# A change to a kernel

A Trainium2 kernel in Tile. Each change is traced through the code before it is run; then its result is given, and at the end why.

## The inputs

From the reference program:

~~~python
kernel_name = 'mk_rec_standalone_d1_rec_5a0562'
def setup_inputs(seed: int = 0):
    np.random.seed(seed)
    _w = jnp.asarray
    def _rec_inputs():
        import jax
        import jax.numpy as jnp
        _rk = jax.random.key(seed)
        r_x = -0.000520686 + 1.00062 * jax.random.normal(jax.random.fold_in(_rk, 1), (1024, 64, 16), jnp.float32)
        return r_x
    r_x = _rec_inputs()
    def _L0_rec_setup():
        import jax, jax.numpy as jnp
        import numpy as np
        B, F, E = (2048, 64, 16)
        CROSS = [128, 128, 128]
        def _cin_forward(x, Ws, bs, fc_w, fc_b, split_half=True):
            x0 = x
            h = x
            xs = []
            n = len(Ws)
            for i in range(n):
                z = jnp.einsum('bfe,bge->bfge', x0, h)
                Bn, f0, fh, e = z.shape
                z = z.reshape(Bn, f0 * fh, e)
                y = jnp.einsum('oc,bce->boe', Ws[i], z) + bs[i][None, :, None]
                if split_half and i != n - 1:
                    half = y.shape[1] // 2
                    x_i, h = (y[:, :half, :], y[:, half:, :])
                else:
                    x_i, h = (y, y)
                xs.append(x_i)
            pooled = jnp.sum(jnp.concatenate(xs, axis=1), axis=2)
            return pooled @ fc_w.T + fc_b
        key = jax.random.key(seed)
        ks = jax.random.split(key, 16)
        x = jax.random.normal(ks[0], (B, F, E), dtype=jnp.float32)
        prev = F
        ws, bs = ([], [])
        fc_in = 0
        for i, out_ch in enumerate(CROSS):
            in_ch = F * prev
            s = 1.0 / np.sqrt(in_ch)
            ws.append(jax.random.uniform(ks[1 + 2 * i], (out_ch, in_ch), jnp.float32, -s, s))
            bs.append(jax.random.uniform(ks[2 + 2 * i], (out_ch,), jnp.float32, -s, s))
            if i != len(CROSS) - 1:
                out_ch //= 2
            prev = out_ch
            fc_in += prev
        sfc = 1.0 / np.sqrt(fc_in)
        fc_w = jax.random.uniform(ks[10], (1, fc_in), jnp.float32, -sfc, sfc)
        fc_b = jax.random.uniform(ks[11], (1,), jnp.float32, -sfc, sfc)
        return {'x': x, 'W0': ws[0], 'b0': bs[0], 'W1': ws[1], 'b1': bs[1], 'W2': ws[2], 'b2': bs[2], 'fc_w': fc_w, 'fc_b': fc_b}
    _L0_rec_all = _L0_rec_setup()
    _L0_rec_in = {k: v for k, v in _L0_rec_all.items() if k in ('W0', 'b0', 'W1', 'b1', 'W2', 'b2', 'fc_w', 'fc_b', )}
    del _L0_rec_all
    return {
        "r_x": r_x,
        "L0_rec_W0": _L0_rec_in["W0"],
        "L0_rec_b0": _L0_rec_in["b0"],
        "L0_rec_W1": _L0_rec_in["W1"],
        "L0_rec_b1": _L0_rec_in["b1"],
        "L0_rec_W2": _L0_rec_in["W2"],
        "L0_rec_b2": _L0_rec_in["b2"],
        "L0_rec_fc_w": _L0_rec_in["fc_w"],
        "L0_rec_fc_b": _L0_rec_in["fc_b"],
    }
~~~

## The kernel

This version passes the check below.

~~~python
from contextlib import ExitStack
import concourse.bass as bass
import concourse.tile as tile
from concourse import mybir
from concourse._compat import with_exitstack
F32 = mybir.dt.float32
AF = mybir.ActivationFunctionType
ALU = mybir.AluOpType
AX = mybir.AxisListType
F = 64
E = 16
B = 1024
CB = 32
N = CB * E
H2 = N // 2
CUT = 24
NCH = B // CB
NI = 4
NJ = 4
NT = NI * NJ
XR = 128 + NI
EXT = 96
HEAD = [2, 3, 0, 1]
NF = len(HEAD)
KEPT = HEAD[-2:]
NV = 260
QS = 16.0
NZ = 14
SPAN = 31
NPAIR = NCH // 2 - 3
GROUPS = [(j, i) for j in range(2) for i in range(NI)]
LATE = 4
FIRST = 7
LAST = 6
ROWS = {**{g: g for g in range(7)}, "plain": 7}
@with_exitstack
def cin_kernel(ctx, tc, xra, xrb, xrd, wh, w0r, w1h, w2t, wx1, wx0, vec, lin, out):
    nc = tc.nc
    ctx.enter_context(tc.manual_schedule())
    const = ctx.enter_context(tc.tile_pool(name="const", bufs=1))
    xp = ctx.enter_context(tc.tile_pool(name="xp", bufs=3))
    sp = ctx.enter_context(tc.tile_pool(name="sp", bufs=2))
    ps = ctx.enter_context(tc.tile_pool(name="ps", bufs=2, space=bass.MemoryType.PSUM))
    dr = ctx.enter_context(tc.tile_pool(name="dr", bufs=1, space=bass.MemoryType.DRAM))
    halves = [slice(0, F), slice(F, 128)]
    turns = {"acc": [0, 1, 2, 3], "set": [4, 5], "y": [6, 7]}
    def bank(name, where, shape=(128, N)):
        if isinstance(where, str):
            n = turns[where].pop(0)
            turns[where].append(n)
        else:
            n = where
        return ps.tile(list(shape), F32, tag=f"bank{n}", name=name, bufs=1)
    def is_turned(k):
        return int(k > 0 and k % 2 == 0)
    def const_tile(name, shape):
        return const.tile(shape, F32, tag=name, name=name)
    blocks = [const_tile(f"z{n}", [128, NI, N]) for n in range(NZ)]
    vacant, left = list(range(NZ)), {}
    def take(uses=1):
        n = vacant.pop(0)
        left[n] = uses
        return n
    def used(n, times=1):
        left[n] -= times
        assert left[n] >= 0
        if left[n] == 0:
            vacant.append(n)
    def flat(n):
        return blocks[n].rearrange("p i n -> p (i n)")
    vs = const_tile("vs", [128, NV])
    fc2, bh1, bh2 = vs[:, 0:1], vs[:, 1:2], vs[0:64, 2:3]
    fcb, fcr = vs[:, 3:4], vs[:, 68:196]
    misc = bank("misc", "acc")
    zeros = nc.const_aps.tensor(0.0, [128, 128])
    for n in (128,) * 5 + (96,):
        nc.tensor.matmul(misc[:, 0:n], zeros, zeros[:, 0:n], start=True, stop=True)
    shift = const_tile("shift", [128, 96])
    nc.gpsimd.memset(shift, 0.0)
    for base in (0, 64, -64):
        nc.gpsimd.affine_select(
            out=shift, in_=shift, compare_op=ALU.not_equal, fill=1.0, base=base,
            pattern=[[-1, 96]], channel_multiplier=1,
        )
    ones = const_tile("ones", [128, 2])
    nc.gpsimd.memset(ones, 0.0)
    nc.gpsimd.memset(ones[0:64, 0:1], 1.0)
    nc.gpsimd.memset(ones[64:128, 1:2], 1.0)
    w_all = const_tile("w_all", [128, NT, 128])
    ws = const_tile("ws", [128, 4, 2 * NI, F])
    v1, v0, dh, dq, dqh = (const_tile(n, [128, F]) for n in ("v1", "v0", "dh", "dq", "dqh"))
    md2 = const_tile("md2", [128, 2, F])
    res = const_tile("res", [128, 128])
    snaps = [const_tile(f"snap{n}", [128, N]) for n in range(4)]
    uu = const_tile("uu", [128, 2, N])
    xas, xbs, xxs, xss, quads = {}, {}, {}, {}, {}
    def load_xa(c, at=slice(0, NI), queues=(nc.sync,)):
        if c not in xas or at.start == 0:
            xas[c] = xp.tile([128, NI, N], F32, tag="xa", name=f"xa_{c}")
        rows = 128 // len(queues)
        for n, queue in enumerate(queues):
            queue.dma_start(
                out=xas[c][rows * n : rows * (n + 1), at, :],
                in_=bass.AP(
                    tensor=xra.tensor, offset=c * XR * N + (at.start + rows * n) * N,
                    ap=[[N, rows], [1, (at.stop - at.start) * N]],
                ),
            )
    def quarter(c, j):
        xbs.setdefault(c, {})[j] = xp.tile([128, N], F32, tag="xb", name=f"xb_{c}_{j}", bufs=9)
        return xbs[c][j]
    def load_xb(c, *js):
        for j in js or range(NJ):
            nc.sync.dma_start(out=quarter(c, j), in_=xrb[c, :, j, :])
    def pair_tile(kept, name, k):
        if k not in kept:
            kept[k] = sp.tile([128, N], F32, tag=name, name=f"{name}_{k}")
        return kept[k]
    def load_xx(k):
        for n in range(2):
            nc.sync.dma_start(out=pair_tile(xxs, "xs", k)[halves[n]], in_=xra[2 * k + n, 0:F])
    def quarter_tile(g, m, tag):
        kept = quads.setdefault(g, {})
        kept[m] = sp.tile([128, N], F32, tag=tag, name=f"quad_{g}_{m}")
        return kept[m]
    def load_quarters(g, *parts, tags=("xx", "d")):
        for m in parts:
            nc.sync.dma_start(out=quarter_tile(g, m, tags[m // 2]), in_=xrd[ROWS[g], m])
    def load_turned(k):
        for n in range(2):
            nc.sync.dma_start(out=pair_tile(xss, "xs", k)[halves[1 - n]], in_=xra[2 * k + n, 0:F])
    def copy_x(c):
        k, x = c // 2, xas[c][:, 0, :]
        nc.scalar.copy(pair_tile(xxs, "xx", k)[halves[c % 2]], x[halves[c % 2]])
    def quad_bank(g, m):
        xbs["quad", g, m] = bank(f"quad_d_{g}_{m}", "y")
        nc.scalar.copy(xbs["quad", g, m], quads[g][m + 1])
    def quad_product(g, m):
        out = quads[g][2 + m // 2]
        nc.vector.tensor_tensor(out, xbs["quad", g, m], quads[g][m], ALU.mult)
    def quad_pair(when, g, m):
        at(when - 2.6, quad_bank, g, m)
        at(when, quad_product, g, m)
    def load_chunk(c):
        load_xa(c)
        load_xb(c)
    c0, c1, c2, c3 = HEAD
    w0b = take()
    w0t = blocks[w0b]
    w2b = [take(), take()]
    w2s = [flat(n) for n in w2b]
    w1b = take()
    w1s = flat(w1b)
    for i in range(NI):
        load_xa(c0, slice(i, i + 1), (nc.sync, nc.scalar) if i == 0 else (nc.sync,))
        nc.sync.dma_start(out=w0t[:, i, :], in_=wh if i == 0 else w0r[:, i - 1, :])
        if i == 0:
            load_xa(c1, slice(0, 1))
    load_xa(c1, slice(1, 4))
    nc.sync.dma_start(out=vs, in_=vec)
    w0s = [w0t[:, i, :].rearrange("p (j v g) -> p j v g", v=2, g=F) for i in range(NI)]
    xb_gps = [quarter("gps", n) for n in range(3)]
    for k in range(2):
        nc.sync.dma_start(out=w2s[k], in_=w2t[k])
    nc.sync.dma_start(out=w1s[:, 0 : 2 * N], in_=w1h[:, 0 : 2 * N])
    load_xa(c2)
    load_xb(c2, 0)
    nc.sync.dma_start(out=w1s[:, 2 * N :], in_=w1h[:, 2 * N :])
    load_xb(c2, 1, 2, 3)
    def shifted(c, j, tag):
        xbs.setdefault(c, {})[j] = bank(f"xp_{c}_{j}", tag)
    def shift_pair(c, js):
        for r, j in enumerate(js):
            for h in range(2):
                at = 4 * j + 3 + 16 * h
                nc.tensor.matmul(
                    xbs[c][j][halves[h]], shift[halves[r], at : at + F],
                    xas[c][halves[r], 0, :], start=True, stop=True,
                )
    w0p = bank("w0p", "set", (128, 2, NJ, F))
    for j, tag in ((1, "y"), (0, "acc"), (2, "set"), (3, "acc")):
        shifted(c0, j, tag)
    shift_pair(c0, (0, 1))
    shift_pair(c0, (2, 3))
    acc = const_tile("acc", [128, 2, NCH // 2, CB])
    hb = const_tile("hb", [128, NF // 2, N])
    accs, zs, ys = {}, {}, {}
    def new_acc(c, n=N, tag="acc"):
        accs[c] = bank(f"acc_{c}", tag, (128, n))
    def product(c, j, first=0, last=NI, engine=nc.vector, uses=1):
        if first == 0:
            zs[c, j] = take(uses)
        at = slice(first, last)
        engine.tensor_tensor(
            blocks[zs[c, j]][:, at, :], xas[c][:, at, :],
            xbs[c][j].unsqueeze(1).to_broadcast([128, last - first, N]), ALU.mult,
        )
    def half_contract(c, *js, last=None):
        for j in js:
            for i in range(NI):
                nc.tensor.matmul(
                    accs[c][halves[i % 2]], w_all[:, j * NI + i, 0:64], blocks[zs[c, j]][:, i, :],
                    start=(j == 0 and i < 2), stop=(j == last and i > 1),
                )
            used(zs[c, j])
    def half_contract_column(c, i, js):
        for j in js:
            for n in range(2):
                nc.tensor.matmul(
                    accs[c][halves[n]], w_all[:, j * NI + i, 0:64],
                    blocks[zs[c, j]][:, i, n * H2 : (n + 1) * H2],
                    start=(i == 0 and j == js[0]), stop=(i == NI - 1 and j == js[-1]),
                )
            if i == NI - 1:
                used(zs[c, j])
    def keep_h1(c):
        if c != c0:
            h, k = halves[c % 2], c // 2
            nc.scalar.activation(hb[h, k, :], accs[c][halves[0]], AF.Identity, bias=bh1[halves[0]])
            nc.scalar.copy(snaps[k][h], accs[c][halves[1]])
            return
        for n in range(2):
            nc.scalar.activation(
                hb[halves[c % 2], c // 2, n * H2 : (n + 1) * H2], accs[c][halves[n]],
                AF.Identity, bias=bh1[halves[n]],
            )
    def head_q_tile(k, j, i):
        t = j * NI + i
        for c in (2 * k, 2 * k + 1):
            nc.tensor.matmul(
                accs[c][halves[1 - c % 2]], w_all[:, t, 64:128], blocks[zs[c, j]][:, i, :],
                start=(t == 0), stop=False, skip_group_check=True,
            )
            used(zs[c, j])
    def factors(c):
        h, acc_c = halves[c % 2], accs[c]
        q = snaps[3][h]
        nc.scalar.activation(
            q, acc_c[64 - h.start : 128 - h.start], AF.Identity, scale=1.0 / QS
        )
        if c in HEAD:
            nc.vector.tensor_tensor(acc_c[h], acc_c[h], hb[h, c // 2, :], ALU.add)
            nc.vector.tensor_tensor(uu[h, 0, :], acc_c[h], q, ALU.mult)
            return
        nc.vector.scalar_tensor_tensor(uu[h, 0, :], acc_c[h], bh1[h], q, ALU.add, ALU.mult)
    def x_v0x(k, to=1):
        nc.vector.scalar_tensor_tensor(
            uu[:, to, :], ys[k], cx, (xss if k > 2 else xxs)[k], ALU.add, ALU.mult
        )
    def sums(k, rows=slice(0, 128), of=slice(0, 2), half=slice(0, CB), at=None):
        nc.vector.tensor_reduce(
            acc[rows, of, k, half],
            uu[rows, of if at is None else at, E * half.start : E * half.stop].rearrange("p k (b e) -> p k b e", e=E),
            AX.X,
            ALU.add,
        )
    def h1_weights(i):
        nc.vector.tensor_tensor(
            w_all[:, i:NT:NI, 0:64], w0s[i][:, :, 0, :], w0p[:, i % 2], ALU.add
        )
    def on_chip(c, j, n):
        nc.scalar.copy(xb_gps[n], xbs[c][j])
        xbs[c][j] = xb_gps[n]
    new_acc(c0, H2)
    shifted(c1, 0, "acc")
    shifted(c1, 3, "y")
    shift_pair(c1, (0, 3))
    nc.scalar.copy(w0p[:, 0], w0s[0][:, :, 1, :])
    h1_weights(0)
    on_chip(c0, 1, 0)
    for i in range(NI):
        for j in (0, 2, 3):
            product(c0, j, i, i + 1)
        product(c0, 1, i, i + 1, engine=nc.gpsimd)
        for n in ((1,), (2, 3), (), ())[i]:
            nc.scalar.copy(w0p[:, n % 2], w0s[n][:, :, 1, :])
            h1_weights(n)
        if i == 0:
            on_chip(c1, 3, 1)
        if i == 2:
            used(w0b)
            for j in (1, 2):
                shifted(c1, j, "y")
            shift_pair(c1, (1, 2))
            on_chip(c1, 2, 2)
        half_contract_column(c0, i, (1, 0, 2, 3) if i else (0, 2, 1, 3))
    new_acc(c1)
    load_xa(c3)
    load_xb(c3, 0, 3, 1, 2)
    fv2 = const_tile("fv2", [128, 32])
    nc.scalar.activation(fv2, fc2.to_broadcast([128, 32]), AF.Identity, scale=QS)
    keep_h1(c0)
    for j in (3, 2):
        product(c1, j, engine=nc.gpsimd)
    product(c1, 0, 0, 2)
    product(c1, 0, 2, 4)
    product(c1, 1)
    v2b = take()
    v2r = flat(v2b)[:, 0:1024].rearrange("p (n c) -> p n c", n=2)
    v2t = res[:, 0:F]
    for n in range(2):
        pv = bank(f"pv2_{n}", ("set", "y")[n])
        for k in range(4):
            nc.tensor.matmul(
                pv[32 * k : 32 * k + 32], fv2, w2s[n][:, k * 512 : (k + 1) * 512],
                start=True, stop=True,
                tile_position=(0, 32 * k),
            )
        nc.vector.transpose(v2r[:, n, :], pv)
        used(w2b[n])
        if n == 0:
            half_contract(c1, 0, 3)
    v2q = v2r.rearrange("p n (s r) -> p (n s) r", r=32)[:, :, 0]
    for h in range(2):
        at = slice(32 * h, 32 * h + 32)
        nc.vector.tensor_copy(v2t[halves[h], at], v2q[halves[h]])
        nc.scalar.copy(v2t[halves[1 - h], at], v2q[halves[h]])
    used(v2b)
    half_contract(c1, 1)
    mb = take()
    m_sb = blocks[mb]
    pms = [
        bank(f"pm_{m}", tag)
        for m, tag in enumerate(("acc", "set", "y", "y"))
    ]
    for m in (0, 1):
        for n in range(2):
            for h in range(2):
                nc.tensor.matmul(
                    pms[m + 2 * n][halves[h ^ n]], v2t[halves[h]],
                    w1s[halves[h], (2 * m + n) * N : (2 * m + n + 1) * N], start=True, stop=True,
                )
    used(w1b)
    cx = const_tile("cx", [128, 1])
    pcx = bank("pcx", "acc", (128, 1))
    for to in halves:
        nc.tensor.matmul(pcx[to], v2t[0:64], bh2, start=True, stop=True)
    half_contract(c1, 2, last=2)
    for m in (0, 2, 1, 3):
        nc.scalar.copy(m_sb[:, m, :], pms[m])
    md = dr.tile([EXT, EXT, F], F32, tag="md", name="md")
    row = EXT * F
    def m_ap(f1, f2, dims):
        return bass.AP(tensor=md.tensor, offset=md.offset + f1 * row + f2 * F, ap=dims)
    m_rows = m_sb.rearrange("p m c -> p (m c)")
    for half, queue in enumerate((nc.sync, nc.scalar)):
        queue.dma_start(
            out=m_ap(0, 32 * half, [[row, F], [1, 32 * F]]), in_=m_rows[halves[half]]
        )
    nc.sync.dma_start(out=m_ap(64, 32, [[row, 32], [1, 32 * F]]), in_=m_rows[64:96])
    nc.sync.dma_start(out=m_ap(32, 64, [[row, 32], [1, 32 * F]]), in_=m_rows[32:64])
    nc.sync.dma_start(out=m_ap(64, 64, [[row, 32], [1, 4 * F]]), in_=m_rows[0:32, 0 : 4 * F])
    nc.sync.dma_start(
        out=m_ap(64, 68, [[row, 4], [4 * F, 7], [1, 4 * F]]),
        in_=m_rows[0:4, 4 * F :].rearrange("p (k c) -> p k c", c=4 * F),
    )
    linear = const_tile("linear", [128, 384])
    nc.sync.dma_start(
        out=linear, in_=bass.AP(tensor=lin.tensor, offset=lin.offset, ap=[[0, 128], [1, 384]])
    )
    used(mb)
    xb2 = bank(f"xp_{c2}_{NJ - 1}", "set")
    nc.scalar.copy(xb2, xbs[c2][NJ - 1])
    xbs[c2][NJ - 1] = xb2
    for j in (0, 1):
        xb3 = bank(f"xp_{c3}_{j}", "y")
        nc.scalar.copy(xb3, xbs[c3][j])
        xbs[c3][j] = xb3
    nc.scalar.activation(cx, pcx, AF.Identity, scale=1.0 / QS)
    keep_h1(c1)
    for c in KEPT:
        copy_x(c)
    new_acc(c2)
    for j in range(NJ):
        product(c2, j, uses=1 + NI)
    product(c3, NJ - 1, engine=nc.gpsimd, uses=1 + NI)
    nc.gpsimd.tensor_tensor(
        ws[:, 0], w_all[:, 8:16, 0:64], w_all[:, 0:8, 0:64], ALU.subtract
    )
    half_contract(c2, *range(NJ), last=3)
    msb = take()
    ms = flat(msb).rearrange("p (v t g) -> p v t g", v=2, g=F)
    nc.gpsimd.memset(ms[halves[0], 1, NI - 1], 0.0)
    def skewed(f1, f2, dims):
        at = len(dims) - 2
        return m_ap(f1, f2, dims[:at] + [[row + F, F]] + dims[at:])
    queues = (nc.sync, nc.scalar)
    def read_columns(j, queue, half):
        n = NI - (j == half == 0)
        queue.dma_start(
            out=ms[halves[half], 1, j * NI : j * NI + n],
            in_=skewed(0, 16 * half + 4 * j + 3, [[row, n], [1, F]]),
        )
    def read_rows(js, queue, half):
        queue.dma_start(
            out=ms[halves[half], 0].rearrange("p (j i) g -> p j (i g)", i=NI)[:, js],
            in_=skewed(
                16 * half + 4 * js.start + 3, 0, [[4 * row, js.stop - js.start], [1, NI * F]]
            ),
        )
    for half, queue in enumerate(queues):
        read_rows(slice(0, 1), queue, half)
        read_columns(0, queue, half)
        read_rows(slice(1, NJ), queue, half)
        for j in range(1, NJ):
            read_columns(j, queue, half)
    new_acc(c3)
    for j in range(NJ - 1):
        product(c3, j, uses=1 + NI)
    keep_h1(c2)
    half_contract(c3, 0, 3, 1, 2, last=2)
    load_xa(4)
    load_xb(4, 3, 0, 1, 2)
    for n, (f1, f2) in enumerate(((0, 32), (32, 0))):
        nc.sync.dma_start(
            out=md2[:, n, :], in_=m_ap(f1, f2, [[0, 4], [row + F, 32], [1, F]])
        )
    def q_weights(j):
        at = slice(j * NI, (j + 1) * NI)
        nc.vector.tensor_tensor(w_all[:, at, 64:128], ms[:, 0, at], ms[:, 1, at], ALU.add)
    keep_h1(c3)
    def add_h1(k, h):
        nc.vector.tensor_tensor(hb[h, k, :], hb[h, k, :], snaps[k][h], ALU.add)
    add_h1(1, halves[1])
    for j in range(2):
        q_weights(j)
    cst = const_tile("cst", [128, 1])
    csl = const_tile("csl", [128, 2])
    turned = const_tile("turned", [128, 2])
    for n in range(2):
        nc.gpsimd.memset(turned[halves[n], n : n + 1], 0.0)
        nc.gpsimd.memset(turned[halves[n], 1 - n : 2 - n], 1.0)
    nc.gpsimd.memset(acc[:, 1, 1, CUT:], 0.0)
    ops = []
    def at(when, fn, *args, **flags):
        ops.append((when, len(ops), fn, args, flags))
    def zipped(when, *columns):
        for n, column in enumerate(columns):
            for m, job in enumerate(column):
                if job is not None:
                    at(when + m + n / len(columns), *job)
    def mm(out, w, rhs, start=False, stop=False):
        nc.tensor.matmul(out, w, rhs, start=start, stop=stop, skip_group_check=True)
    wxs = {}
    def load_wx(v, wx):
        wxs[v] = take()
        nc.sync.dma_start(out=flat(wxs[v]), in_=wx)
    def weigh(v, fc):
        w = flat(wxs[v]).rearrange("p (k c) -> p k c", c=F)
        nc.gpsimd.tensor_tensor(w, w, fc.unsqueeze(1).to_broadcast([128, 32, F]), ALU.mult)
    def add_up(v):
        w = flat(wxs[v]).rearrange("p (k c) -> p k c", c=F)
        nc.vector.tensor_reduce(shift[:, 32 * v : 32 * v + 32], w, AX.X, ALU.add)
        used(wxs[v])
    def place(v, out, scale):
        for m in range(2):
            for h in halves:
                nc.scalar.activation(
                    out[h, 32 * m : 32 * m + 32],
                    shift[halves[m], 32 * v : 32 * v + 32], AF.Identity, scale=scale,
                )
    def turn(to, of):
        for r in range(4):
            nc.scalar.copy(to[32 * r : 32 * r + 32], of[32 * (r ^ 1) : 32 * (r ^ 1) + 32])
    def second(c, j):
        out = bank(f"xp_{c}_{j}", "y")
        nc.scalar.copy(out, xbs[c][j])
        xbs[c][j] = out
    def plain_product(when, c, j):
        at(when - 2.6, second, c, j)
        at(when, product, c, j, uses=NI)
    def new_y(k, where):
        ys[k] = bank(f"y_{k}", where)
    def lane(v, x, outs, far, product, far_outs):
        return [
            [(out, v, x[0], *rest) for out, *rest in outs],
            [(out, v, x[1], cols, False) for out, cols, _ in outs],
            [(out, far, product, *rest) for out, *rest in far_outs],
        ]
    def run_lanes(lanes):
        turned = {"v1": (v1, md2[:, 1]), "v0": (v0, md2[:, 0])}
        for step in range(3):
            for n in range(2):
                for (row, _), jobs in sorted(lanes.items()):
                    if n >= len(jobs[step]):
                        continue
                    out, w, x, cols, start = jobs[step][n]
                    if isinstance(w, str):
                        w = turned[w][row % 2 ^ step]
                    r = slice(32 * row, 32 * row + 32)
                    mm(out, w[r], x[r, cols], start=start)
    everything = slice(0, N)
    def plain_bank():
        nc.scalar.copy(ys[0], quads["plain"][1])
    def plain_product_d():
        nc.vector.tensor_tensor(quads["plain"][2], ys[0], quads["plain"][0], ALU.mult)
    def plain_extras():
        xl, xh, d = (quads["plain"][m] for m in range(3))
        lanes = {}
        for row, c in enumerate((0, 1, 4, 5)):
            h, q = c % 2, 1 - c % 2
            lanes[row, q] = lane(
                "v1", (xl, xh), [(accs[c][halves[q]], everything, False)],
                dq, d, [(accs[c][halves[q]], everything, False)],
            )
            lanes[row, h] = lane(
                "v0", (xl, xh), [(ys[c // 2][halves[h]], everything, True)],
                dh, d, [(accs[c][halves[h]], everything, c < 2)],
            )
        run_lanes(lanes)
    def contract(c, j, i, start=False):
        t, z = j * NI + i, blocks[zs[c, j]][:, i, :]
        start = start and t == 0
        for n in range(2):
            m = n ^ (c % 2)
            mm(accs[c][halves[n]], w_all[:, t, 64 * m : 64 * (m + 1)], z, start=start)
        used(zs[c, j])
    def contract_half(c, j, i, n):
        t = j * NI + i
        mm(
            accs[c][halves[n]], w_all[:, t, 64 * (1 - n) : 64 * (2 - n)],
            blocks[zs[c, j]][:, i, :],
        )
        used(zs[c, j], 0.5)
    def contract_all(when, c, start=False):
        for t in range(NT):
            at(when + t, contract, c, t // NI, t % NI, start)
    ROLES = {}
    def pair_bank(p, name):
        if name not in p:
            n = (p["k"] - 3) % 2
            if not ROLES:
                ROLES["even"] = [turns["acc"][m] for m in (0, 1)]
                ROLES["three"] = [*turns["set"], turns["acc"][2]]
                ROLES["odd"] = turns["acc"][3]
            c = (p["k"] - 3) // 2
            if name == "delta":
                where = ROLES["odd"] if n else ROLES["even"][1]
            elif name == "alpha":
                where = ROLES["three"][c % 3] if n else ROLES["even"][0]
            else:
                where = ROLES["three"][(c + 1 + n) % 3]
            p[name] = bank(f"{name}_{p['k']}", where)
        return p[name]
    def alpha(p):
        return pair_bank(p, "alpha")[p["A"]]
    def delta(p):
        return pair_bank(p, "delta")[p["O"]]
    def beta(p):
        return pair_bank(p, "alpha")[p["O"]]
    def gamma(p):
        return pair_bank(p, "gamma")[p["O"]]
    def spare(p):
        return pair_bank(p, "delta")[p["A"]]
    def w_job(p, out, w, t, name, start=False):
        j, i = t // NI % 2, t % NI
        b = p[name][j]
        mm(out(p), w[:, t], blocks[b][:, i, :], start=start)
        used(b)
    FIRST_ROW, SECOND_ROW = GROUPS[:NI], GROUPS[NI:]
    def w_run(p, out, w, name, start=False, at_t=0, order=GROUPS):
        return [
            (w_job, p, out, w, j * NI + i + at_t, name, start and n == 0)
            for n, (j, i) in enumerate(order)
        ]
    def p1_run(p, order, start=True):
        return w_run(p, alpha, wq_all, "X", start, order=order)
    def p7_run(p, order, start=True):
        return w_run(p, delta, s3, "T3", start, order=order)
    wh_all, wq_all = w_all[:, :, 0:64], w_all[:, :, 64:128]
    s1, s2, s3, s4 = (ws[:, n] for n in range(4))
    def w_product(p, c, j, name, uses, engine=nc.vector):
        p.setdefault(name, {})[j % 2] = b = take(uses)
        engine.tensor_tensor(
            blocks[b], xas[c], xbs[c][j].unsqueeze(1).to_broadcast([128, NI, N]), ALU.mult
        )
    def w_both(p, j):
        bank = xbs[p["b"]][j + 2]
        nc.vector.tensor_tensor(bank, bank, xbs[p["b"]][j], ALU.add)
        xbs[p["b"]][j] = bank
    def w_mix(p, j, out, in0, in1, first=0, last=NI):
        p.setdefault(out, {})
        if j not in p[out]:
            p[out][j] = p["X"][j] if j and p["k"] > 3 else take(9)
        o, x, y = p[out][j], p[in0][j], p[in1][j]
        if in1 == "B21" and j == p["k"] % 2 ^ 1:
            nc.gpsimd.dma_start(out=blocks[o], in_=blocks[y], accum_op=ALU.add)
            return
        nc.gpsimd.tensor_tensor(
            *(blocks[b][:, first:last] for b in (o, x, y)),
            ALU.subtract if in1 == "T3" else ALU.add,
        )
        if last < NI:
            return
        for b in (x, y):
            if b != o:
                used(b)
    def snap_p1(p):
        nc.scalar.copy(beta(p), alpha(p))
    def snap_u2(p):
        nc.scalar.activation(p["t"][p["O"]], alpha(p), AF.Identity, bias=bh1[p["A"]])
    def snap_p7(p):
        nc.scalar.copy(p["hs"][p["A"]], delta(p))
    def w_hb(p):
        to = p["hs"] if p["late"] else p["t"]
        nc.vector.scalar_tensor_tensor(
            to[p["A"]], alpha(p), bh1[p["A"]], p["hs"][p["A"]], ALU.add, ALU.add
        )
    def w_ha(p):
        rows = p["O"] if p["late"] else slice(0, 128)
        nc.vector.tensor_tensor(p["hs"][rows], p["delta"][rows], p["t"][rows], ALU.add)
    def snap_spare(p):
        nc.scalar.copy(hb[p["A"], 0, :], spare(p))
    def w_qb(p):
        nc.vector.tensor_tensor(alpha(p), alpha(p), hb[p["A"], 0, :], ALU.add)
    def w_uu(p):
        nc.vector.scalar_tensor_tensor(
            uu[:, 0], p["alpha"], 1.0 / QS, p["hs"], ALU.mult, ALU.mult
        )
    def make_pair(t, p, when, mixed):
        a, b = p["a"], p["b"]
        for when, c, j, name, uses in (
            (when[0], b, 2, "B22", 5), (when[1], b, 0, None, 0), (when[2], b, 0, "T3", 9),
            (when[3], a, 0, "X", 5), (when[4], b, 3, "B22", 5), (when[5], b, 1, None, 0),
            (when[6], b, 1, "T3", 9), (when[7], a, 1, "X", 13 if p["k"] > 3 else 5), (when[8], a, 2, "B21", 5),
            (when[9], a, 3, "B21", 5),
        ):
            if name is None:
                at(t + when, w_both, p, j)
                continue
            if name == "B21" and j == 2 and p["k"] == 3:
                at(t + when, w_product, p, c, j, name, uses, engine=nc.gpsimd)
                continue
            if name != "T3":
                ahead = 3.3 if p["k"] > 4 and name == "B22" and j == 2 else 2.7
                if p["k"] == 3 and name == "X" and j == 1:
                    ahead = 10.9
                at(t + when - ahead, second, c, j)
            at(t + when, w_product, p, c, j, name, uses)
        t2, t1, t4 = ("T2", "X", "T3"), ("T3", "B22", "T2"), ("T2", "T2", "B21")
        for when, j, names in zip(
            mixed, (0, 1, 1, 0, 1, 1, 0), (t2, (*t2, 0, 2), (*t2, 2), t1, t1, t4, t4)
        ):
            if names == t4 and j and p["k"] % 2:
                at(t + when - 1.5, w_mix, p, j, *names, 0, 2)
                names = (*t4, 2)
            at(t + when, w_mix, p, j, *names)
        at(t + 29, lambda: used(p["B21"][p["k"] % 2 ^ 1]))
    def p4_run(p):
        order = SECOND_ROW + FIRST_ROW if p["k"] % 2 else GROUPS
        return w_run(p, delta, wh_all, "T2", at_t=2 * NI, order=order)
    def first_fill(p):
        return p4_run(p)[-LATE : -LATE // 2]
    def second_fill(p):
        return p4_run(p)[-LATE // 2 :]
    def late_run(p, out=alpha, first=0, last=2 * NI):
        return w_run(p, out, s4, "B22", out is gamma)[first:last]
    def pair_lanes(lanes, r, n, tiles):
        xl, xh, da, db = tiles
        y, cols = ys[r["k"]], {"A": r["k"] % 2, "O": 1 - r["k"] % 2}
        b_main, b_other = (spare, alpha) if r["late"] else (alpha, spare)
        for chunk, side, main, other, own, there in (
            ("b", "A", b_main, b_other, 2 * n + 1, 2 * n), ("a", "O", beta, delta, 2 * n, 2 * n + 1),
        ):
            late = r["late"] and chunk == "b"
            lanes[own, cols[side]] = lane(
                "v1", (xl, xh), [(main(r), everything, late)],
                dqh if late else dq, da, [(main(r), everything, False)],
            )
            lanes[there, cols[side]] = lane(
                "v0", (xl, xh), [(y[r[side]], everything, True)],
                dh, db, [(other(r), everything, chunk == "b" and not late)],
            )
    def joint_extras(q, p):
        tiles, lanes = [quads[p["k"] // 2 - 2][m] for m in range(4)], {}
        for n, r in enumerate((q, p)):
            ys[r["k"]] = pair_bank(r, "y")
            pair_lanes(lanes, r, n, tiles)
        run_lanes(lanes)
    def window(t, p, a_column, o_column, p1, p7, u2):
        zipped(t, *(a_column, o_column)[:: -1 if p["k"] % 2 else 1])
        at(t + p1 - 0.4, snap_p1, p)
        at(t + p7 - 0.2, snap_p7, p)
        at(t + u2 - 0.4, snap_u2, p)
    def first_window(t, p, after, left):
        window(
            t, p,
            p1_run(p, GROUPS) + left[1][:2] + w_run(p, alpha, s2, "T2")
            + left[1][2:] + w_run(p, alpha, s1, "T3"),
            p7_run(p, GROUPS) + left[0][:2]
            + w_run(p, beta, wq_all, "B21", False, 2 * NI) + left[0][2:]
            + p1_run(after, FIRST_ROW) + p4_run(p)[:-LATE],
            8, 8, 18,
        )
    def a_leads(t, p, before, after):
        window(
            t, p,
            p1_run(p, SECOND_ROW, False) + first_fill(before) + w_run(p, alpha, s2, "T2")
            + second_fill(before)
            + w_run(p, alpha, s1, "T3") + p7_run(after, FIRST_ROW),
            p7_run(p, GROUPS) + late_run(before) + w_run(p, beta, wq_all, "B21", False, 2 * NI)
            + p4_run(p)[:-LATE],
            4, 8, 14,
        )
        at(t + 15.9, joint_extras, before, p)
        at(t + 24, snap_spare, p)
    def o_leads(t, p, before, after):
        cross = w_run(p, beta, wq_all, "B21", False, 2 * NI)
        lead = late_run(p, gamma, 0, NI) if after is None else p1_run(after, FIRST_ROW)
        window(
            t, p,
            p1_run(p, SECOND_ROW + FIRST_ROW) + first_fill(before) + w_run(p, alpha, s2, "T2")
            + second_fill(before) + w_run(p, alpha, s1, "T3"),
            p7_run(p, SECOND_ROW, False) + late_run(before)
            + cross[:-2] + lead[:2] + cross[-2:] + lead[2:] + p4_run(p)[:-LATE],
            8, 4, 18,
        )
    def end_pair(t, p, whens):
        hb_, ha, uu_, xv, add = whens
        at(t + hb_, w_hb, p)
        at(t + ha, w_ha, p)
        if p["late"]:
            at(t + uu_ - 0.05, w_qb, p)
        at(t + uu_, w_uu, p)
        at(t + xv, x_v0x, p["k"])
        at(t + add, sums, p["k"])
    def load_pair(t, p, b0, a0, b1, a1):
        a, b = p["a"], p["b"]
        at(t + b0, load_xa, b)
        at(t + b0, load_xb, b, 2, 0)
        at(t + a0, load_xa, a)
        at(t + a0, load_xb, a, 0)
        at(t + b1, load_xb, b, 3, 1)
        at(t + a1, load_xb, a, 1, 2, 3)
        early, k = p["k"] > 3, p["k"]
        if k == NCH // 2 - 1:
            at(t - 6, load_quarters, LAST, 3, 2, 1, 0)
            at(t + 1.2, load_turned, k)
            quad_pair(t + 17.5, LAST, 2)
            return
        g = (k - 3) // 2
        if not p["late"]:
            at(t + (25 if early else 11), load_quarters, g, 3, 2, 1, 0)
        at(t + 1.2, load_turned, k)
        quad_pair(t + (6.9 if p["late"] else 31 + 4.5 if early else 27), g, 0 if p["late"] else 2)
    def last_q_weights():
        q_weights(NJ - 1)
        used(msb)
    def w_sums(m):
        h, q = w_all[:, 8 * m : 8 * m + 8, 0:64], w_all[:, 8 * m : 8 * m + 8, 64:128]
        if m:
            nc.gpsimd.tensor_tensor(ws[:, 3], q, ws[:, 1], ALU.subtract)
            nc.gpsimd.tensor_tensor(dq, md2[:, 0, :], md2[:, 1, :], ALU.add)
            nc.gpsimd.tensor_tensor(dh, vs[:, 4:68], vs[:, 196:260], ALU.add)
            nc.gpsimd.tensor_tensor(dqh, dq, dh, ALU.subtract)
            nc.scalar.activation(ws[:, 1], ws[:, 1], AF.Identity, scale=-1.0)
            return
        nc.gpsimd.tensor_tensor(ws[:, 2], h, q, ALU.subtract)
        nc.gpsimd.tensor_tensor(ws[:, 1], ws[:, 0], q, ALU.add)
    for c in KEPT:
        at(-17, new_acc, c, tag="set")
    for m in range(NT):
        at(m - 16, head_q_tile, 0, m // NI, m % NI)
    at(-15, q_weights, 2)
    at(-14, last_q_weights)
    at(-16, w_sums, 0)
    at(-6.9, w_sums, 1)
    for j, when in enumerate((-12.3, -10.5, -6)):
        plain_product(when, 4, j)
    T0 = 33
    at(-7, load_chunk, 5)
    at(-6.7, load_wx, 0, wx0)
    at(-0.1, load_wx, 1, wx1)
    for when, c in ((-7, 4), (1, 5)):
        at(when, copy_x, c)
    for v, fc, mul, add, put in ((0, fcr[:, 0:64], 4, 16.6, 16.65), (1, fcr[:, 64:128], 5, 16.7, 16.75)):
        at(mul, weigh, v, fc)
        at(add, add_up, v)
        at(put, place, v, v1 if v else v0, QS if v else 1.0)
        at(put + 0.01, turn, md2[:, v], v1 if v else v0)
    for j in range(2):
        plain_product(-3 + 2.6 * j, 5, j)
    for when, c, j in ((-12, 4, 3), (-2, 5, 2), (-1, 5, 3)):
        at(when, product, c, j, engine=nc.gpsimd, uses=NI)
    for k in (0, 2):
        at(-0.6, new_y, k, "acc")
        at(27.5, x_v0x, k, k // 2)
        at(27.9, sums, k, slice(0, 128), slice(1, 2), slice(0, CB), slice(k // 2, k // 2 + 1))
    for c in (4, 5):
        at(-0.5, new_acc, c)
    contract_all(0, 4, start=True)
    for t in range(NT - 3):
        at(16 + t, contract, 5, t // NI, t % NI, True)
    at(8, load_quarters, "plain", 0, 1, tags=("xs",))
    at(8, quarter_tile, "plain", 2, "d")
    at(16, plain_bank)
    at(16.5, plain_product_d)
    at(27.1, plain_extras)
    for c in (0, 1):
        at(34.5, factors, c)
    at(34.6, sums, 0, slice(0, 128), slice(0, 1))
    for c, when in ((4, 15.5), (5, 21.4)):
        at(T0 + when, factors, c)
    at(T0 + 29.1, sums, 2, slice(0, 128), slice(0, 1))
    pairs = [
        {
            "k": k, "A": halves[k % 2], "O": halves[1 - k % 2],
            "b": 2 * k + k % 2, "a": 2 * k + 1 - k % 2,
            "hs": snaps[2 * (k % 2)], "t": snaps[3 - 2 * (k % 2)], "late": k % 2 == 0,
        }
        for k in range(3, 3 + NPAIR)
    ]
    for n, p in enumerate(pairs):
        t = T0 + SPAN * n
        q, after = pairs[n - 1], pairs[n + 1] if n + 1 < NPAIR else None
        if n == 0:
            load_pair(t, p, -39.9, -33.3, -39.8, -27)
            make_pair(
                t, p, (-23.4, -20.7, -20.4, -16.5, -17.2, -16.8, -15.8, -5.2, -13.5, 3),
                (-14, -5.1, -5, 7.2, 12.4, 17.6, 15.9),
            )
            first_window(
                t, p, after, [[(contract_half, 5, 3, i, h) for i in (1, 2, 3)] for h in range(2)]
            )
        else:
            load_pair(t, p, -34, -28, -27.8, -27.7)
            make_pair(
                t, p, (-21.4, -18.7, -18.4, -15.8, -12.2, -9.5, -6.1, -6.2 if n % 2 else -2, 1.6, 4.2),
                (-5, 1.6, 3.6, 7.2 if n % 2 else 0.2, 12.4, 18.6, 18.5 if n % 2 else 16.9),
            )
            (a_leads if n % 2 else o_leads)(t, p, q, after)
            if n % 2:
                end_pair(t, q, (0.7, 21.4, 21.5, 21.3, 36))
            else:
                end_pair(t, q, (0.7, 22.3, 22.4, 9.9, 36))
    NP = NCH // 2
    QP = NP // 4
    res = res.rearrange("p (k b) -> p k b", b=CB)
    outs = out.rearrange("(k h b) o -> h k (b o)", h=2, b=CB)
    po = []
    def pool(k0, k1, part=0, rows=ones, **flags):
        g, at = k0 // QP, slice(k0 % QP, (k1 - 1) % QP + 1)
        nc.tensor.matmul(
            po[0][32 * g : 32 * g + 2, at, :], rows, acc[:, part, k0:k1, :],
            tile_position=(0, 32 * g), skip_group_check=True, **flags,
        )
    def finish(k0, k1, queue):
        g, at = k0 // QP, slice(k0 % QP, (k1 - 1) % QP + 1)
        rows = slice(32 * g, 32 * g + 2)
        nc.scalar.activation(
            res[rows, at, :], po[0][rows, at, :], AF.Identity, bias=cst[rows]
        )
        queue.dma_start(out=outs[:, k0:k1, :], in_=res[rows, at, :])
    def linear_terms():
        for m, factor in enumerate((fcr, linear[:, 256:384])):
            terms = linear[:, 128 * m : 128 * m + 128]
            nc.gpsimd.tensor_tensor(terms, terms, factor, ALU.mult)
    def constants():
        total = csl[:, 0:1]
        nc.vector.tensor_reduce(total, linear[:, 0:256], AX.X, ALU.add)
        nc.scalar.activation(cst, total, AF.Identity, bias=fcb, scale=float(E))
        nc.scalar.activation(csl, cst.to_broadcast([128, 2]), AF.Identity, scale=1.0 / (128 * E))
    at(-15.4, add_h1, 0, slice(0, 128))
    at(-15.8, linear_terms)
    at(-13.8, constants)
    t, q = T0 + SPAN * NPAIR, pairs[-1]
    first, cuts = slice(0, CUT), (slice(0, E * CUT), slice(E * CUT, N))
    ends, hxs = [], []
    def new_ends():
        for n, cols in enumerate(cuts):
            ends.append(
                bank(f"q_{n}", (ROLES["three"][2], ROLES["odd"])[n], (128, cols.stop - cols.start))
            )
    def end_q(c, t, n):
        z = zs[c, t // NI]
        mm(
            ends[n][halves[1 - c % 2]], w_all[:, t, 64:128], blocks[z][:, t % NI, cuts[n]],
            start=(t == 0 and n == 0),
        )
        used(z, 0.5)
    def end_extras():
        hx = bank("hx", "y")
        hxs.append(hx)
        for k, where in ((q["k"], ROLES["three"][0]), (1, "y")):
            new_y(k, where)
        tiles, lanes = [quads[LAST][m] for m in range(4)], {}
        pair_lanes(lanes, q, 0, tiles)
        for c in (2, 3):
            h, o = c % 2, 1 - c % 2
            outs = [(ends[n][halves[o]], cuts[n], n == 1) for n in range(2)]
            lanes[c, o] = lane(
                "v1", tiles[:2], outs,
                dq, tiles[2], [(out, cols, False) for out, cols, _ in outs],
            )
            lanes[c, h] = lane(
                "v0", tiles[:2], [(ys[1][halves[h]], everything, True)],
                dh, tiles[2], [(hx[halves[h]], everything, True)],
            )
        run_lanes(lanes)
    def end_h():
        hx, h = hxs.pop(), hb[:, 1, :]
        nc.vector.tensor_tensor(h, hx, h, ALU.add)
        for n in range(2):
            nc.scalar.copy(snaps[3][halves[1 - n]], h[halves[n]])
    def end_uu(n):
        cols = cuts[n]
        nc.vector.scalar_tensor_tensor(
            uu[:, 0, cols], ends[n], 1.0 / QS, snaps[3][:, cols], ALU.mult, ALU.mult
        )
    def end_gamma():
        at_a = snaps[0][q["A"]]
        nc.scalar.copy(at_a, gamma(q))
        nc.vector.tensor_tensor(alpha(q), alpha(q), at_a, ALU.add)
    def quarters():
        return [(0, 1), (2, QP)] + [(n, n + QP) for n in range(QP, NP, QP)]
    def exchanged():
        return snaps[1][:, 0 : (NP - 3) * CB].rearrange("p (k b) -> p k b", b=CB)
    def exchange():
        for n in range(2):
            nc.scalar.copy(exchanged()[halves[n]], acc[halves[1 - n], 1, 3:NP, :])
    def add_parts():
        for k0, k1 in ((0, 1), (2, 3)):
            done = acc[:, :, k0:k1, :]
            nc.vector.tensor_tensor(done[:, 0], done[:, 0], done[:, 1], ALU.add)
        done = acc[:, 0, 3:NP, :]
        nc.vector.tensor_tensor(done, done, exchanged(), ALU.add)
        po.append(bank("po", ROLES["three"][0], (128, QP, CB)))
    def pools():
        for k in range(0, NP, QP):
            pool(k, k + QP, start=True, stop=k > 0)
        for m in quarters():
            finish(*m, nc.sync)
    for n in (2, 3):
        at(t - 34 + 6 * (n - 2), load_xa, n)
        at(t - 33.5 + 6 * (n - 2), load_xb, n)
    quad_pair(t - 3, LAST, 0)
    at(t - 11.9, load_xx, 1)
    for when, c, j in ((-21.4, 2, 0), (-18.6, 3, 0), (-15.8, 2, 1), (-12.2, 3, 1), (-6.1, 2, 2), (-4.2, 3, 2)):
        plain_product(t + when, c, j)
    for when, c in ((-5, 2), (0, 3)):
        at(t + when, product, c, NJ - 1, engine=nc.gpsimd, uses=NI)
    end_pair(t, q, (0.7, 12.5, 12.9, 9.5, 13.4))
    at(t + 12.2, end_gamma)
    at(t - 0.1, new_ends)
    zipped(
        t,
        [(end_q, 3, m, 0) for m in range(FIRST)] + p4_run(q)[-LATE:]
        + [(end_q, 3, m, 0) for m in range(FIRST, NT)],
        [(end_q, 2, m, 0) for m in range(FIRST)] + late_run(q, first=NI)
        + [(end_q, 2, m, 0) for m in range(FIRST, NT)],
    )
    at(t + 6.9, end_extras)
    at(t + 9.9, end_h)
    at(t + 13.9, exchange)
    at(t + 13.6, x_v0x, 1)
    at(t + 13.7, sums, 1, of=slice(0, 1), at=slice(1, 2))
    t += 23
    at(t - 8, add_parts)
    at(t - 0.2, end_uu, 0)
    at(t - 0.1, sums, 1, of=slice(1, 2), half=first, at=slice(0, 1))
    zipped(
        t,
        *[[(end_q, c, m, 1) for m in range(NT)] for c in (3, 2)]
    )
    at(t + 8, pools)
    for when, n, fn, args, flags in sorted(ops, key=lambda op: op[:2]):
        fn(*args, **flags)
    last = cuts[1]
    end_uu(1)
    pool(1, 2, 1, rows=turned, start=False, stop=True)
    pl = bank("pl", ROLES["three"][1], (2, N - E * CUT))
    nc.tensor.matmul(pl, ones, uu[:, 1, last], start=True, stop=False)
    nc.tensor.matmul(
        pl, csl, nc.const_aps.tensor(1.0, [128, N - E * CUT]), start=False, stop=False
    )
    nc.tensor.matmul(pl, turned, uu[:, 0, last], start=False, stop=True)
    nc.scalar.activation(res[0:2, 1], po[0][0:2, 1], AF.Identity, bias=cst[0:2])
    nc.sync.dma_start(out=outs[:, 1, first], in_=res[0:2, 1, first])
    rl = hb[0:2, 0, 0 : CB - CUT]
    nc.vector.tensor_reduce(rl, pl.rearrange("p (b e) -> p b e", e=E), AX.X, ALU.add)
    nc.sync.dma_start(out=outs[:, 1, CUT:], in_=rl)
def kernel(r_x, L0_rec_W0, L0_rec_b0, L0_rec_W1, L0_rec_b1, L0_rec_W2, L0_rec_b2, L0_rec_fc_w, L0_rec_fc_b):
    import numpy as np
    import concourse.bacc as bacc
    from concourse.bass_utils import run_bass_kernel_spmd as run
    p = np.arange(128)[:, None]
    t = np.arange(NT)[None, :]
    f = (p % F + t % NI) % F
    g = (p % F + 16 * (p // F) + 4 * (t // NI) + 3) % F
    x = np.asarray(r_x).reshape(NCH, CB, F, E).transpose(0, 2, 1, 3).reshape(NCH, F, N)
    xra = x[:, np.arange(XR) % F]
    xrb = x[:, g[:, ::NI]]
    four = 6 + 4 * np.arange(6)[:, None] + np.array([0, 1, 3, 2])
    four = np.concatenate([four, [[30, 31, 2, 3], [0, 1, 4, 5]]])
    xrd = np.stack([
        x[four[:, turn], half : half + 32].reshape(-1, 128, N)
        for turn in ([0, 1, 2, 3], [1, 0, 3, 2]) for half in (0, 32)
    ], axis=1)
    w0 = np.asarray(L0_rec_W0).reshape(128, F, F)
    w1 = np.asarray(L0_rec_W1).reshape(128, F, F)
    w2 = np.asarray(L0_rec_W2).reshape(128, F, F)
    w0p = np.stack([w0[64:, f, g], w0[64:, g, f]]).transpose(2, 3, 0, 1)
    d = np.arange(F // 2)
    w0p[:F, NI - 1, 1] = 0
    w0p = w0p.reshape(128, NJ, NI, 2 * F).transpose(0, 2, 1, 3).reshape(128, NI, N)
    w1q = w1[64:].reshape(64, 2, 2, 16 * F)
    w1q = np.stack([w1q[:, :, 0], w1q[:, ::-1, 1]], axis=2).transpose(1, 0, 2, 3)
    w1q = w1q.reshape(128, 2, 2, N).transpose(0, 2, 1, 3).reshape(128, 32 * F)
    b0, b1, b2 = (np.asarray(b) for b in (L0_rec_b0, L0_rec_b1, L0_rec_b2))
    fc = np.asarray(L0_rec_fc_w)[0]
    vec = np.concatenate([
        np.stack([
            fc[128:], np.tile(b0[64:], 2), np.tile(b1[64:], 2),
            np.full(128, np.asarray(L0_rec_fc_b)[0]),
        ], axis=1),
        np.tile(w0[64:, d, d + 32].T, (4, 1)),
        np.tile(fc[:128], (128, 1)),
        np.tile(w0[64:, d + 32, d].T, (4, 1)),
    ], axis=1)
    def summed(w):
        return w.reshape(w.shape[0], F, 2, 32).transpose(2, 1, 3, 0).reshape(128, -1)
    ins = {
        "xra": xra,
        "xrb": xrb,
        "xrd": xrd,
        "wh": w0p[:, 0],
        "w0r": w0p[:, 1:],
        "w1h": w1q,
        "w2t": w2.reshape(128, 2, 2, 16, 2, 32).transpose(2, 0, 1, 4, 3, 5).reshape(2, 128, 32 * F),
        "wx1": summed(w1[:64]),
        "wx0": summed(w0[:64]),
        "vec": vec,
        "lin": np.concatenate([b0[:64], b1[:64], b2, fc[128:]]),
    }
    nc = bacc.Bacc("TRN2", target_bir_lowering=False, num_devices=1)
    arrays, args = {}, []
    for name, a in ins.items():
        a = np.ascontiguousarray(a)
        arrays[f"in_{name}"] = a
        args.append(nc.dram_tensor(f"in_{name}", a.shape, mybir.dt.from_np(a.dtype), kind="ExternalInput").ap())
    o = nc.dram_tensor("out_0", (B, 1), F32, kind="ExternalOutput").ap()
    with tile.TileContext(nc) as tc:
        cin_kernel(tc, *args, o)
    r = run(nc, [arrays], core_ids=[0])
    return r.results[0]["out_0"]
~~~

## The check

Each version is built for the chip and then run in the instruction-level simulator with its race detector on. The run must end, and the outputs must be finite and agree with the reference within bounds. A version can fail by a data race, a semaphore race, a deadlock, NaN or inf, wrong values, a read of memory that it has not written, or a refusal by the build. The simulator fills memory that was never written with NaN and refuses most reads of bytes that still belong to an earlier tile. Tile gives a tile its slot at its first write; tiles of one tag take their slots in the order in which the code first writes them, while other ready work may be reordered; a deadlock over slots is found when the kernel is built.

## Change 1, to the kernel above

~~~diff
--- before.py
+++ after.py
@@ -784,18 +784,18 @@
         at(when, product, c, j, engine=nc.gpsimd, uses=NI)
     for k in (0, 2):
         at(-0.6, new_y, k, "acc")
-        at(27.5, x_v0x, k, k // 2)
-        at(27.9, sums, k, slice(0, 128), slice(1, 2), slice(0, CB), slice(k // 2, k // 2 + 1))
+        at(28, x_v0x, k, k // 2)
+        at(28.1, sums, k, slice(0, 128), slice(1, 2), slice(0, CB), slice(k // 2, k // 2 + 1))
     for c in (4, 5):
         at(-0.5, new_acc, c)
     contract_all(0, 4, start=True)
     for t in range(NT - 3):
         at(16 + t, contract, 5, t // NI, t % NI, True)
-    at(8, load_quarters, "plain", 0, 1, tags=("xs",))
-    at(8, quarter_tile, "plain", 2, "d")
+    at(5.9, load_quarters, "plain", 0, 1, tags=("xs",))
+    at(5.9, quarter_tile, "plain", 2, "d")
     at(16, plain_bank)
-    at(16.5, plain_product_d)
-    at(27.1, plain_extras)
+    at(16.65, plain_product_d)
+    at(34.9, plain_extras)
     for c in (0, 1):
         at(34.5, factors, c)
     at(34.6, sums, 0, slice(0, 128), slice(0, 1))
~~~

### Trace

1. Hunks, in order.
 - `x_v0x` for k = 0, 2 goes from 27.5 to 28, and its `sums` from 27.9 to 28.1. These touch `ys[k]`, `uu[:, 0]`/`uu[:, 1]` and `acc[:, 1, k]`.
 - `load_quarters("plain", 0, 1)` and `quarter_tile("plain", 2)` go from 8 to 5.9. These touch tags "xs" and "d".
 - `plain_product_d` goes from 16.5 to 16.65. It touches `ys[0]` and `quads["plain"]`.
 - `plain_extras` goes from 27.1 to 34.9. It touches `accs` 0, 1, 4, 5, `ys[0]` and `ys[2]`.

2. The emission order is fixed by `sorted(ops, key=lambda op: op[:2])`. These `at` calls carry no T0 offset, so the keys are absolute.
 - Old order: plain_extras 27.1, x_v0x 27.5, sums 27.9, factors 34.5.
 - New order: x_v0x 28, sums 28.1, pair 3's window from t = 33, factors 34.5, sums 34.6, plain_extras 34.9.
 - The producer has moved behind its consumers.

3. Does something else fill `ys[2]` before 28? `at(-0.6, new_y, k, "acc")` only calls `bank(...)`, that is `ps.tile`, which writes nothing. `plain_bank` copies into `ys[0]` only. `joint_extras` sets `ys` for pairs with k of 3 and up, and `end_extras` sets `ys[q["k"]]` and `ys[1]`. The only write to `ys[2]` is in `plain_extras`: for c = 4, 5 the lane `(ys[c // 2][halves[h]], everything, True)`, halves 0 and 1, now at 34.9. At 28, `x_v0x(2, 1)` runs `scalar_tensor_tensor(uu[:, 1, :], ys[2], cx, xxs[2], ...)`. So all 128 rows of y_2 are read with no earlier write in the code. The tile has no slot at that moment, since its first write comes later.

4. What does `x_v0x(0, 0)` see? `ys[0]` was filled at 16 by `nc.scalar.copy(ys[0], quads["plain"][1])`. It therefore reads raw x values, not the v0 product. That is finite, but the wrong operand for `acc[:, 1, 0]`.

5. Does the late `plain_extras` also harm `factors`? `factors(0)` and `factors(1)` at 34.5 read `accs[c]`, forming q and `uu`, and 34.6 sums that. The v1 terms for c = 0, 1 and the dh terms are added only at 34.9, so those two chunks also lose them. Chunks 4 and 5 are read at 48.5 and 54.4, after 34.9, so they keep theirs.

6. Banks: who follows y_0 and y_2? In the order -0.6, -0.5 the "acc" turns go to y_0, y_2, acc_4, acc_5, and four takes return `turns["acc"]` to its starting order. At 33 `ROLES["even"]` is `turns["acc"][0]` and `[1]`, so alpha_3 lands in y_0's bank and delta_3 in y_2's bank, each with `bufs=1`. alpha_3's first matmul, at 33, needs y_0 released, but y_0's last accessor is now the TensorE work at 34.9. delta_3 is also first written before y_2. If TensorE keeps the code order, alpha_3 waits for matmuls behind it in its own queue, which is a slot cycle. Whether the builder may pull those matmuls ahead is not decided by the printed lines. This is a second fault, besides step 3.

7. Are the "xs" slots affected? The two plain tiles hold both slots (`bufs=2`). `load_turned(3)` at 34.2 needs plain 0's slot, still read as `xl` at 34.9. That DMA waits on TensorE. The wait closes only if 34.9 can run, so it adds to step 6 rather than standing alone.

8. Does the earlier load at 5.9 reach an older tenant? Before it, tag "xs" has no first write: `load_xx(1)` comes at t - 11.9 of the tail, and the KEPT and chunk 4, 5 copies use tag "xx". The first "d" tile is plain 2 as well; it is written at 16.65, after `plain_bank` at 16. Both places close. `plain_product_d` at 16.65 reads `ys[0]` after its copy at 16 and falls between `add_up` at 16.6 and 16.7, with which it shares no tile; that one is sound.

9. Weighing. The read of y_2 at 28 precedes every write of that tile on any schedule, since no earlier writer exists for it to depend on. It also comes first in the code, at 28 against 33 for the bank cycle. The rival is that the builder reports the slot cycle of step 6 first; the wrong sums of steps 4 and 5 come only after both. The version is expected to fail, most likely as a read of memory never written.

Verdict before the run: it reads memory that it has not written, or goes out of bounds (chance of passing: 2 in 100).

### Result

The version deadlocked.

~~~text
DeadlockException: Deadlock detected!
Tile xs_3_644 (needed by I-645, InstDMACopy from kernel.py::131) is waiting for a slot of tag 'xs' of pool 'sp' (bufs=2); all of that tag's slots are held by quad_plain_0_530, quad_plain_1_532.
Tile alpha_3_641 (needed by I-642, InstMatmult from kernel.py::443) is waiting for a slot of tag 'bank2' of pool 'ps' (bufs=1); all of that tag's slots are held by y_0_505.
If the tiles on a line above must be live at the same time, raise bufs= for their tag or give some of them another tag.
  line 1042, in kernel: with tile.TileContext(nc) as tc:
~~~

## Trying a fix

Steps 6 and 7 found it: alpha_3_641 waits for bank2, held by y_0_505, and xs_3_644 for the xs slots of quad_plain_0_530 and quad_plain_1_532, all held until plain_extras at 34.9. That line must precede the readers at 28, which also cures step 3.

~~~diff
--- before.py
+++ after.py
@@ -796,5 +796,5 @@
     at(16, plain_bank)
     at(16.65, plain_product_d)
-    at(34.9, plain_extras)
+    at(27.1, plain_extras)
     for c in (0, 1):
         at(34.5, factors, c)
~~~

At 27.1 plain_extras fills y_0 and y_2 before x_v0x at 28, and the last uses of both precede pair 3's matmuls at 33; the plain tiles finish before load_turned at 34.2, and factors at 34.5 gets its terms. The other moves stay: the load at 5.9 finds both xs slots unused, and plain_product_d at 16.65 still follows the copy at 16. The remaining risk is a fault hidden behind the deadlock, which looks small. Chance of passing: 96 in 100.

The patched version passed the check.

The run confirms that emitting `plain_extras` before pair 3's window removes the slot cycle and leaves no fault the check can see, though the patched version was not run on a chip. The patch cures the fault and gives up the delay of that one line. The other five moved lines stay, passing together, none tested alone.

## Why change 1 failed

A slot is released only after its holder's last access, and `tc.manual_schedule()` suggests that each engine keeps the written order, so a first matmul cannot wait for a matmul emitted behind it. On that reading the DMA into xs_3 alone would only have waited for TensorE; it is stuck because `plain_extras` stands behind alpha_3's first matmul there. Before the change, `plain_extras` at 27.1 finished with the two plain tiles, and `x_v0x` at 27.5 finished with y_0 and y_2, all ahead of pair 3's first writes.

On a chip. The build stops while the instructions are being ordered, so no program exists and nothing reaches a chip.

The trace in hindsight. Step 9 went wrong: it ranked the read of y_2 at 28 above the slot cycle because it "comes first in the code". The check says that a deadlock over slots is found when the kernel is built, before the simulator executes any read, so emission time does not rank the two.

Step 6 had the right cycle, then left it open as "not decided by the printed lines". `ctx.enter_context(tc.manual_schedule())` is printed near the top of the kernel and points to the written order.

Steps 6 and 9 misplace the time slightly: for odd k `window` reverses its columns, so delta_3 starts at 33 and alpha_3 at 33.5.

The second fault, in steps 3 to 5, follows from the code, but the failing run stopped before it could show. The patched version does not have it, since `plain_extras` at 27.1 precedes those readers. Step 5 understates its part: `head_q_tile` writes only `halves[1 - c % 2]` of acc_0 and acc_1, and the first write of `halves[c % 2]` is the matmul with start flag `c < 2` in `plain_extras`. Besides the missing v1 terms, `factors` at 34.5 would read 64 rows of each tile that nothing has written.

To carry over. When a change delays the last use of a tile, list the tiles that next take its bufs=1 tag or full slots and see whether that use now stands behind their first writes, in one engine's queue or through a chain of waits. A slot cycle found this way is reported at the build, ahead of any bad read or wrong value.
